# A change to a kernel

A Trainium2 kernel in raw Bass. Each change is traced through the code before it is run; then its result is given, and at the end why.

## The inputs

From the reference program:

~~~python
kernel_name = 'mk_seq_postln_d1_jaxref_r8_d602ba'
_drawn_inputs = setup_inputs
def setup_inputs(seed: int=0):
    np.random.seed(seed)
    _w = jnp.asarray
    def _L0_attn_setup():
        import jax, jax.numpy as jnp
        import numpy as np
        DIM = 128
        N_HEADS = 16
        B, T = (2, 256)
        key = jax.random.key(seed)
        ks = jax.random.split(key, 9)
        s = 1.0 / np.sqrt(DIM)
        return {'x': jax.random.normal(ks[0], (B, T, DIM), dtype=jnp.float32), 'Wq': jax.random.normal(ks[1], (DIM, DIM), dtype=jnp.float32) * s, 'bq': jnp.zeros((DIM,), dtype=jnp.float32), 'Wk': jax.random.normal(ks[2], (DIM, DIM), dtype=jnp.float32) * s, 'bk': jnp.zeros((DIM,), dtype=jnp.float32), 'Wv': jax.random.normal(ks[3], (DIM, DIM), dtype=jnp.float32) * s, 'bv': jnp.zeros((DIM,), dtype=jnp.float32), 'Wo': jax.random.normal(ks[4], (DIM, DIM), dtype=jnp.float32) * s, 'bo': jnp.zeros((DIM,), dtype=jnp.float32)}
    _L0_attn_in = _L0_attn_setup()
    def _L0_ffn_setup():
        import jax, jax.numpy as jnp
        import numpy as np
        B, S, D, E, F = (2, 128, 128, 14, 256)
        key = jax.random.key(seed)
        k0, k1, k2, k3 = jax.random.split(key, 4)
        h = jax.random.normal(k0, (B, S, D), jnp.float32)
        gate_w = jax.random.normal(k1, (E, D), jnp.float32) * 0.02
        w1 = jax.random.normal(k2, (E, D, F), jnp.float32) * (1.0 / np.sqrt(D).astype(np.float32))
        b1 = jnp.zeros((E, F), jnp.float32)
        w2 = jax.random.normal(k3, (E, F, D), jnp.float32) * (1.0 / np.sqrt(F).astype(np.float32))
        b2 = jnp.zeros((E, D), jnp.float32)
        return {'h': h, 'gate_w': gate_w, 'w1': w1, 'b1': b1, 'w2': w2, 'b2': b2}
    _L0_ffn_in = _L0_ffn_setup()
    _d = {'L0_attn_x': _L0_attn_in['x'], 'L0_attn_Wq': _L0_attn_in['Wq'], 'L0_attn_bq': _L0_attn_in['bq'], 'L0_attn_Wk': _L0_attn_in['Wk'], 'L0_attn_bk': _L0_attn_in['bk'], 'L0_attn_Wv': _L0_attn_in['Wv'], 'L0_attn_bv': _L0_attn_in['bv'], 'L0_attn_Wo': _L0_attn_in['Wo'], 'L0_attn_bo': _L0_attn_in['bo'], 'L0_ffn_gate_w': _L0_ffn_in['gate_w'], 'L0_ffn_w1': _L0_ffn_in['w1'], 'L0_ffn_b1': _L0_ffn_in['b1'], 'L0_ffn_w2': _L0_ffn_in['w2'], 'L0_ffn_b2': _L0_ffn_in['b2']}
    _x0 = _d['L0_attn_x']
    _d['L0_attn_x'] = jax.random.normal(jax.random.fold_in(jax.random.key(seed), 1), (8, 512, 128), dtype=_x0.dtype)
    del _x0
    return _d
def setup_inputs(seed=0):
    import zlib
    import numpy as np
    out = dict(_drawn_inputs(seed))
    spreads = {'L0_attn_bq': (0.0, 0.63),
     'L0_attn_bk': (0.0, 0.8),
     'L0_attn_bv': (0.0, 0.1),
     'L0_attn_bo': (0.0, 0.1),
     'L0_ffn_b1': (0.0, 0.348),
     'L0_ffn_b2': (0.0, 0.1)}
    factors = {}
    for name, (base, spread) in spreads.items():
        noise = np.random.default_rng([zlib.crc32(name.encode()), seed]).standard_normal(out[name].shape)
        drawn = base * np.exp(spread * noise) if base else spread * noise
        out[name] = jnp.asarray(drawn.astype(out[name].dtype))
    for name, factor in factors.items():
        out[name] = (out[name] * factor).astype(out[name].dtype)
    return out
~~~

## The kernel

This version passes the check below. Parts that the changes do not touch are left out, as marked.

~~~python
from contextlib import ExitStack
import concourse.bass as bass
from concourse import mybir
ALU = mybir.AluOpType
ACT = mybir.ActivationFunctionType
AX = mybir.AxisListType
F32 = mybir.dt.float32
F32R = mybir.dt.float32r
BF16 = mybir.dt.bfloat16
I32 = mybir.dt.int32
def post_ln_attention_moe(nc, x, xT, WqT, bq, WkT, bk, WvT, bv, WoT, bo, gateT, w1, b1T, w2, b2, out):
    B, T, D = x.shape
    P = 128
    H = 16
    HD = D // H
    NQ = T // P
    NG = H // 4
    E, _, F = w1.shape
    FC = F // P
    NTOK = B * T
    TILES = NTOK // P
    TOPK = 2
    REG = NTOK + P
    ROW = D + 4
    DUMP = E * REG
# ... lines 26 to 28 left out
    WR = 4
# ... lines 30 to 32 left out
    NT = NTOK * TOPK // P + E - 1
    SCALE = 1.0 / float(D) ** 0.5
# ... lines 35 to 41 stand in the diff
            return ctx.enter_context(nc.sbuf_tensor(name, shape, dt))
        def sem(name):
            return ctx.enter_context(nc.semaphore(name))
        dq = nc.dram_tensor("dq", [H, 4, HD, T], F32).ap()
        dk = nc.dram_tensor("dk", [H, 4, HD, T], F32).ap()
# ... lines 47 to 54 stand in the diff
        gate_sb = sb("gate_sb", [P, E])
        bq_sb, bk_sb, bv_sb = (sb(n, [P, 1]) for n in ("bq_sb", "bk_sb", "bv_sb"))
        bo_bc = sb("bo_bc", [P, D])
        experts = sb("experts", [P, E, WCOLS])
        b1_sb = sb("b1_sb", [P, E, FC])
        xT_sb = sb("xT_sb", [P, T])
# ... lines 61 to 67 stand in the diff
        probs = sb("probs", [P, 2, 2, 5 * T])
        oT_sb = sb("oT_sb", [P, T])
        rz = sb("rz", [P, NQ * 4])
        o_sb = sb("o_sb", [P, T])
# ... lines 72 to 75 left out
        st = sb("st", [P, NQ, 6])
        mv = sb("mv", [P, NQ, 2])
# ... lines 78 to 80 left out
        x1 = [sb("x1_first", [P, NQ, ROW]), sb("x1_second", [P, NQ, ROW])]
# ... lines 82 to 84 left out
        lg = sb("lg", [P, NQ, E])
# ... lines 86 to 95 left out
        pos = sb("pos", [P, TOPK, NQ], I32)
        slot = sb("slot", [P, TOPK, NQ])
# ... lines 98 to 118 left out
        psum = ctx.enter_context(nc.psum_tensor("psum", [P, 8, T], F32))
        ps_s = psum[:, 0:4, :].rearrange("p (s k) t -> p s k t", s=2)
        ps_t = psum[:, 4:6, :]
        ps_o = psum[:, 6, :]
        ps_m = psum[:, 7, :]
        S = {n: sem(n) for n in """
            pool_turn dve_turn sp_turn const_loaded weights_loaded experts_loaded bias_placed tab_T
            idents_ready masks_ready iota_ready const_ready kst_zeroed scratch_src scratch_set
            xT_loaded xTv_loaded x_loaded xbo_ready
            q_hi_done k_hi_done qk_stored
# ... lines 129 to 135 stand in the diff
            """.split()}
        ITEMS = ("m", "ot", "q", "k", "v", "on", "wo", "x1t", "lg", "rk")
        filled = {n: sem(n + "_filled") for n in ITEMS}
        drained = {n: sem(n + "_drained") for n in ITEMS}
        xs_loaded = [sem(f"xs_loaded_{r}") for r in range(STEP)]
        y_scattered = [sem(f"y_scattered_{r}") for r in range(STEP)]
        o_loaded = [sem(f"o_loaded_{u}") for u in range(FIN)]
# ... lines 143 to 157 stand in the diff
            return b + (c + n) // NG, (c + n) % NG
# ... lines 159 to 167 stand in the diff
        ORDER = sorted(MISC)
        def before(b, c, k):
            n = ORDER.index((c, k))
            bb = b
            for _ in range(2 * len(ORDER)):
                n -= 1
                if n < 0:
                    n, bb = len(ORDER) - 1, bb - 1
                item = MISC[ORDER[n]]
                ob, _, count = owner(bb, ORDER[n][0], item)
                if live(ob):
                    return item, count + 1
            return None
        def batches(eng, body):
            body(-1)
            body(0)
            with eng.Fori(1, B - 2) as b:
                body(b)
            body(B - 2)
            body(B - 1)
            body(B)
        def pipeline(eng, step, count, unroll, lag, lookup=None):
            def body(i, steps):
                found = [None] * (steps + LOOK)
                for r in range(steps):
                    if lookup and r % LOOK == 0:
                        engine, row, top = lookup
                        _, found[r:r + LOOK] = nc.values_load_multi_w_load_instructions(
                            tile_ei[row:row + 1, bass.ds(i * STEP + r, LOOK)], engines=(engine,),
                            min_val=0, max_val=top,
                            skip_runtime_bounds_check_because="the table's entries are clamped as they are made")
                    step(i, r, found[r])
# ... lines 200 to 205 left out
        def expert_steps(eng, step, lag, lookup=None):
# ... lines 207 to 230 left out
        def _(sp):
            def hold(s, n):
                sp.wait_ge(s, n)
                if not isinstance(n, int):
                    sp.sem_inc(S["sp_turn"], 1)
# ... lines 236 to 256 left out
            def load_stacks(b, c):
                if not (isinstance(b, int) and b == 0):
                    hold(S["st_filled"], (b - 1) * NBANK * NG + (c + 1) * NBANK)
                hold(S["qk_stored"], (b + 1) * 96)
# ... lines 261 to 268 stand in the diff
                    if live(nb):
                        if isinstance(nb, int) and nb == 0:
                            if ncg == 0:
                                sp.wait_ge(S["scratch_set"], 16 * 3)
                            sp.wait_ge(S["kst_zeroed"], ncg + 1)
                        load_stacks(nb, ncg)
                    if isinstance(b, int) and (b, c) == (-1, 2):
# ... lines 276 to 303 stand in the diff
                                         ).then_inc(S["xT_loaded"], 16)
                    if c == 1 and live(b) and live(b + 1):
                        hold(filled["v"], b + 1)
                        sp.dma_start(xTv_sb[:], xT[bass.ds(b + 1, 1)].rearrange("b d t -> (b d) t")
# ... lines 308 to 348 left out
            for u in range(FIN):
                sp.wait_ge(out_stored[u], 16 * (B // FIN))
        @block.gpsimd
# ... lines 352 to 366 stand in the diff
                pool.memset(kst[:, c].bitcast(F32), 0.0).then_inc(S["kst_zeroed"], 1)
            pool.iota(rev[:], [[0, NQ], [-1, E]], base=E, channel_multiplier=0,
# ... lines 369 to 381 left out
            def turn():
                pool.sem_inc(S["pool_turn"], 1)
# ... lines 384 to 390 left out
            def body(b):
                for c in range(NG):
                    if live(b):
                        n = (b * NG + c) * NBANK
                        for p in range(2):
                            if c == 1 and p == 1 and live(b - 1):
                                reciprocal_spread(b - 1)
                            pr = probs[:, c % 2, p, :]
                            for upto, view in (
                                    (4, pr[:, 0:4 * T].rearrange("p (n t) -> p n t", t=T)[:, :, 0:P]),
                                    (4, pr[:, 2 * T:4 * T].rearrange("p (n t) -> p n t", t=T)[:, :, 3 * P:4 * P]),
                                    (5, pr[:, 4 * T:5 * T].rearrange("p (n t) -> p n t", t=2 * P)[:, :, 0:P])):
                                pool.wait_ge(S["exp_done"], n + 5 * p + upto)
                                turn()
# ... lines 405 to 410 stand in the diff
                        pool.wait_ge(S["x_loaded"], 16 * (b + 1))
                        turn()
                        if not (isinstance(b, int) and b == 0):
                            pool.wait_ge(drained["wo"], b)
                            turn()
                        else:
# ... lines 417 to 435 stand in the diff
                pool.wait_ge(S["y_copied"], j + 1)
                pool.indirect_dma_start(
                    o_dram, bass.IndirectOffsetOnAxis(xs[:, u, D:D + 1].bitcast(I32), 0), y_sb[:, u, :], None,
                    bounds_check=TOPK * NTOK - 1, oob_is_err=False).then_inc(y_scattered[u], 16)
# ... lines 440 to 460 left out
        def _(act):
# ... lines 462 to 469 left out
            def split_hi(b, name, bias):
# ... lines 471 to 473 left out
                else:
                    act.wait_ge(S["qk_stored"], b * 96)
                act.activation(nat[name + "_hi"][:], ps_m, ACT.Identity, bias=bias[:, 0:1]
                               ).then_inc(S[name + "_hi_done"], 1)
            def body(b):
                for c in range(NG):
# ... lines 480 to 487 stand in the diff
                                act.wait_ge(S["pv_filled"], n + 1)
# ... lines 489 to 494 stand in the diff
                        if item == "m":
                            _, oc, n = owner(b, c, "m")
                            act.wait_ge(filled["m"], n + 1)
                            if not (isinstance(n, int) and n < 2):
                                act.wait_ge(S["m_rows"], 16 * (n - 1))
                            act.activation(nmrow[:, oc % 2, :], ps_m[0:16, 0:P], ACT.Copy).then_inc(drained["m"], 1)
                        if item == "q":
                            split_hi(ob, "q", bq_sb)
                        if item == "k":
                            split_hi(ob, "k", bk_sb)
# ... lines 505 to 511 stand in the diff
                            act.wait_ge(filled["on"], ob + 1)
                            if isinstance(ob, int) and ob == 0:
# ... lines 514 to 526 stand in the diff
                if tile_live(j):
                    u = j % STEP
# ... lines 529 to 531 left out
                    act.activation(xsT[:, u % 2, :], psum[:, u % 2, 0:P], ACT.Copy).then_inc(S["xsT_copied"], 1)
# ... lines 533 to 544 left out
            def fin_step(i, r, _):
# ... lines 546 to 548 left out
                for k in range(TOPK):
                    for n in range(NQ):
                        last = act.activation(diag[:, u % 2, k, n, :], ident[:], ACT.Copy,
# ... lines 552 to 556 left out
        def _(pe):
            def score_unit(b, c, u):
                n = (b * NG + c) * NUNIT + u
                if u == 0:
# ... lines 561 to 581 stand in the diff
                    pe.wait_ge(S["m_rows"], 16 * (b * NG + c + 1))
                if not (isinstance(n, int) and n < 2):
                    pe.wait_ge(S["exp_done"], n - 1)
                pair, kk = k // 5, k % 5
                for g in (2 * pair, 2 * pair + 1):
# ... lines 587 to 607 stand in the diff
                    return
                prev = before(b, c, k)
                if prev is not None:
                    pe.wait_ge(drained[prev[0]], prev[1])
# ... lines 612 to 621 stand in the diff
                    pe.wait_ge(S["xT_loaded"], 16 * (ob + 1))
                    last = pe.matmul(ps_m, (wq_sb if item == "q" else wk_sb)[:], xT_sb[:], start=True, stop=True)
                if item == "v":
# ... lines 625 to 627 left out
                    for i in range(NQ):
                        last = pe.matmul(ps_m[:, P * i:P * i + P], xTv_sb[:, P * i:P * i + P], wv_sb[:],
# ... lines 630 to 648 left out
                if item == "rk":
# ... lines 650 to 652 left out
                    for i in range(NQ):
                        for o in range(i + 1, NQ):
                            pe.matmul(ps_m[:, E * o:E * o + E], ones[:], hotb[:, i, :], start=False, stop=False,
                                      skip_group_check=True)
                        last = pe.matmul(ps_m[:, EB:EB + E], ones[:], hotb[:, i, :], start=False, stop=(i == NQ - 1),
                                         skip_group_check=True)
                last.then_inc(filled[item], 1)
            def body(b):
                for c in range(NG):
                    sb_, sc_ = ahead(b, c, 2)
# ... lines 663 to 677 stand in the diff
            pe.wait_ge(drained["rk"], B)
            pe.wait_ge(S["tab_link"], TAB_STEPS)
            pe.transpose(ps_m[0:2, 0:P], tile_tab[:], ident[:]).then_inc(S["tab_T"], 1)
# ... lines 681 to 728 left out
        def _(dve):
            def linker(s, base):
                n = [0]
                def link(ins):
                    n[0] += 1
                    ins.then_inc(s, 1)
                    dve.wait_ge(s, base + n[0])
                return link
            dve.memset(probs[0:H, 0, 0, 0:T], 0.0).then_inc(S["scratch_src"], 1)
# ... lines 738 to 756 stand in the diff
                    return
                first = isinstance(ob, int) and ob == 0
                done = drained[item]
                if item in ("q", "k"):
                    dve.wait_ge(S[item + "_hi_done"], ob + 1)
                    bias = bq_sb if item == "q" else bk_sb
                    if not first:
                        dve.wait_ge(S["qk_stored"], ob * 96)
# ... lines 765 to 798 stand in the diff
                    dve.wait_ge(S["rank_link"], 5 * ob + 1)
                    dve.tensor_tensor(nxt[:], nxt[:], ps_m[:, EB:EB + E], ALU.add).then_inc(done, 1)
# ... lines 801 to 807 stand in the diff
                    k, cur, n = (0, lg, 0) if part == 0 else (1, lg2, 6)
                    if part == 0:
                        dve.wait_ge(drained["lg"], b + 1)
# ... lines 811 to 827 left out
                if part == 5:
                    top_wait(b, 10)
                    dve.tensor_tensor(hot[1][:], rev[:], bc(top[:, 3, :]), ALU.is_equal).then_inc(link, 1)
                    top_wait(b, 11)
                    dve.tensor_tensor(hotb[:], hot[0][:], hot[1][:], ALU.add).then_inc(S["hot_ready"], 1)
                if part == 6:
                    dve.tensor_tensor(lgm[:, bass.ds(b * EB, EB)].rearrange("p (i e) -> p i e", i=NQ), lg[:],
# ... lines 835 to 847 stand in the diff
                    for k, t in ((0, tmp), (1, tm1)):
                        dve.tensor_tensor(t[:], hot[k][:], rank[:], ALU.mult).then_inc(link, 1)
                if part == 1:
                    for k, t in ((0, tmp), (1, tm1)):
                        dve.wait_ge(link, 5 * b + 2 + k)
                        dve.tensor_reduce(posf[:, k, :], t[:], AX.X, ALU.add).then_inc(link, 1)
                if part == 2:
                    dve.wait_ge(link, 5 * (b + 1))
# ... lines 856 to 867 stand in the diff
                for c in range(NG):
                    if isinstance(b, int) and b == -1 and c == 1:
                        dve.memset(ones[:], 1.0).then_inc(S["const_ready"], 1)
                        dve.memset(vst[:, :, :, HD + 1:32], 0.0).then_inc(S["const_ready"], 1)
# ... lines 872 to 893 stand in the diff
                        if (c, k) in RANK_AT and live(b - 1):
                            for part in RANK_AT[c, k]:
                                rank_part(b - 1, part)
# ... lines 897 to 964 left out
                        dve.sem_inc(S["dve_turn"], 1)
                    for n in range(NQ):
                        dve.wait_ge(S["fin_stats"], NQ * q + n + 1)
                        dve.sem_inc(S["dve_turn"], 1)
# ... lines 969 to 1005 left out
~~~

## The check

Each version is built for the chip and then run in the instruction-level simulator with its race detector on. The run must end, and the outputs must be finite and agree with the reference within bounds. A version can fail by a data race, a semaphore race, a deadlock, NaN or inf, wrong values, a read of memory that it has not written, or a refusal by the build. The simulator fills memory that was never written with NaN and refuses most reads of bytes that still belong to an earlier tile.

## Change 1, to the kernel above

~~~diff
--- before.py
+++ after.py
@@ -35,7 +35,7 @@
     EPS = 1e-5
     NEG = -1e30
     NBANK = 10
-    NUNIT = 6
+    NUNIT = 5
     EB = NQ * E
     with ExitStack() as ctx:
         def sb(name, shape, dt=F32):
@@ -47,8 +47,8 @@
         xs_dram = nc.dram_tensor("xs_dram", [DUMP + P, ROW], F32).ap()
         o_dram = nc.dram_tensor("o_dram", [TOPK * NTOK, D], F32).ap()
         ident = sb("ident", [P, P])
-        cmask = sb("cmask", [P, P])
-        identr, cmaskr = sb("identr", [P, P], F32R), sb("cmaskr", [P, 2, P], F32R)
+        hident = sb("hident", [P, 3, P], BF16)
+        hmask = sb("hmask", [P, 3, 2, P], BF16)
         tri = sb("tri", [P, P], BF16)
         ones = sb("ones", [P, P], BF16)
         wq_sb, wk_sb, wv_sb, wo_sb = (sb(n, [P, P]) for n in ("wq_sb", "wk_sb", "wv_sb", "wo_sb"))
@@ -61,7 +61,7 @@
         xTv_sb = sb("xTv_sb", [P, T])
         nat = {n: sb(n, [P, T], F32R) for n in ("q_hi", "q_lo", "k_hi", "k_lo")}
         qst = sb("qst", [P, NG, T], F32R)
-        kst = sb("kst", [P, NG, 4, T], F32R)
+        kst = sb("kst", [P, NG, 2, T], F32R)
         vst = sb("vst", [P, NQ, H, 32])
         nmax = sb("nmax", [P, NG, 16])
         nmrow = sb("nmrow", [16, 2, P], F32R)
@@ -129,7 +129,7 @@
             m_rows st_filled exp_done s_filled s_reduced masked
             pv_filled oT_copied rz_ready
             stats_ready aggr_ready vpe_ready rstd_ready x1_ready x1_ids x1b_ready xr_copied
-            top_link hot_ready rank_link pos_ready scattered
+            top_link hot_ready rank_link pos_ready scattered slot_ready
             gate_exp tab_link tables_ready padded gate_link
             xsT_filled xsT_copied w_copied h_filled gelu_done y_filled y_copied
             diag_ready summed clipped residual_added fin_stats fin_aggr fin_vpe fin_rstd fin_ready
@@ -143,15 +143,25 @@
         out_stored = [sem(f"out_stored_{u}") for u in range(FIN)]
         qk_loaded = [sem(f"qk_loaded_{c}") for c in range(NG)]
         MISC = {
-            (0, 1): "m", (0, 3): "q", (0, 5): "k", (0, 7): "v", (0, 9): "ot",
-            (1, 1): "m", (1, 2): "on", (1, 4): "wo", (1, 9): "ot",
-            (2, 1): "m", (2, 2): "x1t", (2, 4): "lg", (2, 9): "ot",
-            (3, 1): "m", (3, 3): "rk", (3, 9): "ot"}
-        LN_AT = (1, 6)
-        TOP_AT = {(2, 5): (0, 1, 2, 3), (2, 6): (4, 5), (3, 1): (6,)}
-        RANK_AT = {(3, 4): (0, 1, 2)}
-        UNIT_AT = {0: 0, 2: 1, 3: 2, 5: 3, 7: 4, 8: 5}
-        PV_AT = 5
+            (0, 0): "q", (0, 3): "m", (0, 4): "k", (0, 8): "v",
+            (1, 0): "on", (1, 2): "wo", (1, 4): "m",
+            (2, 1): "m", (2, 2): "x1t", (2, 4): "lg",
+            (3, 1): "m", (3, 3): "rk"}
+        UNIT_AT = {0: 0, 2: 1, 4: 2, 6: 3, 8: 4}
+        UNIT_PARTS = ([(0, 3, 0)], [(1, 3, 0)], [(0, 2, 0), (0, 0, 3 * P)], [(1, 2, 0), (1, 0, 3 * P)],
+                      [(0, 1, 0), (1, 1, 2 * P)])
+        UNIT_K = {u: k for k, u in UNIT_AT.items()}
+        PV_AT = {1: (0,), 3: (1,), 5: (3, 2)}
+        PV_MASKS = {0: 4, 1: 4, 3: 5, 2: 6}
+        OT_COPY_AT, OT_AT = 6, 7
+        SHARED_AT = {(0, 2): "q", (0, 6): "k", (1, 3): "wo", (2, 5): "lg", (3, 5): "rk"}
+        STATS_AT = {(1, 4): (0, 1), (1, 5): (2, 3)}
+        AGGR_AT = (1, 5)
+        LN_AT = {(1, 8): (0, 1), (1, 9): (2, 3)}
+        TOP_AT = {(2, 6): (0,), (2, 7): (1,), (2, 8): (2,), (2, 9): (3,), (3, 0): (4,), (3, 1): (5,), (3, 2): (6,)}
+        RANK_AT = {(3, 5): (0,), (3, 6): (1,), (3, 7): (2,)}
+        NTOP = 13
+        SCATTER_AT = {(3, 1): (0, 1), (0, 0): (2, 3, 4), (0, 1): (5, 6, 7)}
         def live(b):
             return not isinstance(b, int) or 0 <= b < B
         def ahead(b, c, n):
@@ -159,9 +169,6 @@
         def owner(b, c, item):
             if item == "m":
                 bb, cc = ahead(b, c, 1)
-                return bb, cc, bb * NG + cc
-            if item == "ot":
-                bb, cc = ahead(b, c, -1)
                 return bb, cc, bb * NG + cc
             bb = b + {"q": 1, "k": 1, "v": 0}.get(item, -1)
             return bb, None, bb
@@ -261,8 +268,16 @@
                 sp.dma_start(qst[:, c, :].bitcast(F32), dq.rearrange("(g c) r d t -> c g (r d) t", c=NG)[c]
                              ).then_inc(qk_loaded[c], 16)
                 for g in range(4):
-                    sp.dma_start(kst[32 * g:32 * g + 32, c, g, :].bitcast(F32),
+                    sp.dma_start(kst[32 * g:32 * g + 32, c, g % 2, :].bitcast(F32),
                                  dk[NG * g + c].rearrange("r d t -> (r d) t")).then_inc(qk_loaded[c], 16)
+            def store_parts(b, name):
+                d, hi_done = (dq, "q_hi_done") if name == "q" else (dk, "k_hi_done")
+                hi_parts, lo_part = ((0, 1), 2) if name == "q" else ((0, 2), 1)
+                hold(S[hi_done], b + 2)
+                for r in hi_parts:
+                    sp.dma_start(d[:, r], nat[name + "_hi"][:].bitcast(F32)).then_inc(S["qk_stored"], 16)
+                hold(drained[name], b + 2)
+                sp.dma_start(d[:, lo_part], nat[name + "_lo"][:].bitcast(F32)).then_inc(S["qk_stored"], 16)
             def body(b):
                 for c in range(NG):
                     nb, ncg = ahead(b, c, 3)
@@ -276,28 +291,19 @@
                         load_weights()
                     if isinstance(b, int) and (b, c) == (0, 2):
                         load_experts()
-                    for k in range(NBANK):
-                        item = MISC.get((c, k))
-                        if item == "m":
-                            ob, oc, n = owner(b, c, "m")
-                            if live(ob):
-                                hold(drained["m"], n + 1)
-                                sp.dma_start(qst[24:P:32, oc, :].bitcast(F32).rearrange("g (i q) -> g i q", i=NQ),
-                                             nmrow[:, oc % 2, :].bitcast(F32)
-                                             ).then_inc(S["m_rows"], 16)
                     if c == 0 and live(b + 1):
                         if not (isinstance(b, int) and b < 0):
                             for cc in range(NG):
                                 hold(qk_loaded[cc], (b + 1) * 80)
-                        for name, d, hi_done in (("q", dq, "q_hi_done"), ("k", dk, "k_hi_done")):
-                            hold(S[hi_done], b + 2)
-                            hi_parts, lo_part = ((0, 1), 2) if name == "q" else ((0, 2), 1)
-                            for r in hi_parts:
-                                sp.dma_start(d[:, r],
-                                             nat[name + "_hi"][:].bitcast(F32)).then_inc(S["qk_stored"], 16)
-                            hold(drained[name], b + 2)
-                            sp.dma_start(d[:, lo_part],
-                                         nat[name + "_lo"][:].bitcast(F32)).then_inc(S["qk_stored"], 16)
+                        store_parts(b, "q")
+                    ob, oc, n = owner(b, c, "m")
+                    if live(ob):
+                        hold(drained["m"], n + 1)
+                        sp.dma_start(qst[24:P:32, oc, :].bitcast(F32).rearrange("g (i q) -> g i q", i=NQ),
+                                     nmrow[:, oc % 2, :].bitcast(F32)
+                                     ).then_inc(S["m_rows"], 16)
+                    if c == 0 and live(b + 1):
+                        store_parts(b, "k")
                         if live(b + 2):
                             hold(filled["k"], b + 2)
                             sp.dma_start(xT_sb[:], xT[bass.ds(b + 2, 1)].rearrange("b d t -> (b d) t")
@@ -352,15 +358,19 @@
         def _(pool):
             pool.memset(kst[:, 0].bitcast(F32), 0.0).then_inc(S["kst_zeroed"], 1)
             pool.memset(ident[:], 0.0).then_inc(S["idents_ready"], 1)
-            pool.memset(cmask[:], 0.0).then_inc(S["masks_ready"], 1)
+            pool.memset(hmask[:], 0.0).then_inc(S["masks_ready"], 1)
             pool.memset(tri[:], 1.0).then_inc(S["masks_ready"], 1)
+            pool.memset(hident[:], 0.0).then_inc(S["masks_ready"], 1)
             pool.wait_ge(S["idents_ready"], 1)
             pool.affine_select(out=ident[:], in_=ident[:], compare_op=ALU.not_equal, fill=1.0, base=0,
                                pattern=[[-1, P]], channel_multiplier=1).then_inc(S["idents_ready"], 1)
             pool.memset(kst[:, 1].bitcast(F32), 0.0).then_inc(S["kst_zeroed"], 1)
-            pool.wait_ge(S["masks_ready"], 2)
-            pool.affine_select(out=cmask[:], in_=cmask[:], compare_op=ALU.is_ge, fill=NEG, base=0,
-                               pattern=[[-1, P]], channel_multiplier=1).then_inc(S["masks_ready"], 1)
+            pool.wait_ge(S["masks_ready"], 3)
+            pool.affine_select(out=hmask[:], in_=hmask[:], compare_op=ALU.is_ge, fill=NEG, base=-(P // 2),
+                               pattern=[[P // 2, 3], [0, 2], [-1, P]], channel_multiplier=1
+                               ).then_inc(S["masks_ready"], 1)
+            pool.affine_select(out=hident[:], in_=hident[:], compare_op=ALU.not_equal, fill=1.0, base=-(P // 2),
+                               pattern=[[P // 2, 3], [-1, P]], channel_multiplier=1).then_inc(S["masks_ready"], 1)
             pool.affine_select(out=tri[:], in_=tri[:], compare_op=ALU.is_gt, fill=0.0, base=0,
                                pattern=[[1, P]], channel_multiplier=-1).then_inc(S["masks_ready"], 1)
             for c in range(2, NG):
@@ -405,6 +415,7 @@
                                 pool.affine_select(out=view, in_=view, compare_op=ALU.is_ge, fill=0.0, base=0,
                                                    pattern=[[0, view.shape[1]], [1, P]], channel_multiplier=-1
                                                    ).then_inc(S["masked"], 1)
+                            send_rows(b, c, p)
                     if c == 1 and not live(b) and live(b - 1):
                         reciprocal_spread(b - 1)
                     if c == 2 and live(b):
@@ -417,19 +428,45 @@
                             pool.wait_ge(S["weights_loaded"], 16 * 7)
                         pool.tensor_tensor(xbo[:], xb[:], bo_bc[:].unsqueeze(1).to_broadcast([P, NQ, D]),
                                            ALU.add).then_inc(S["xbo_ready"], 1)
-                    if c == 3 and live(b - 1):
-                        pool.wait_ge(S["pos_ready"], b)
-                        turn()
-                        pool.wait_ge(S["x1_ids"], b)
-                        turn()
-                        pool.wait_ge(S["x1b_ready"], b)
-                        turn()
-                        for k in range(TOPK):
-                            for i in range(NQ):
-                                turn()
-                                pool.indirect_dma_start(
-                                    xs_dram, bass.IndirectOffsetOnAxis(pos[:, k, i:i + 1], 0), x1[k][:, i, :], None,
-                                    bounds_check=DUMP - 1).then_inc(S["scattered"], 16)
+                    if c == 2 and live(b - 1):
+                        place_ids(b - 1)
+                    if not live(b):
+                        for p in range(2):
+                            send_rows(b, c, p)
+            def place_ids(b):
+                if not (isinstance(b, int) and b == 0):
+                    pool.wait_ge(S["scattered"], b * NQ * TOPK * 16)
+                    turn()
+                    pool.wait_ge(S["slot_ready"], b)
+                    turn()
+                for k in range(TOPK):
+                    pool.tensor_copy(x1[k][:, :, D:D + 1].bitcast(I32), slot[:, k, :].unsqueeze(2)
+                                     ).then_inc(S["x1_ids"], 1)
+                pool.wait_ge(S["x1_ids"], TOPK * (b + 1))
+                turn()
+                pool.tensor_scalar(slot[:], slot[:], float(T), None, ALU.add).then_inc(S["slot_ready"], 1)
+            def send_rows(b, c, p):
+                if (c, p) not in SCATTER_AT:
+                    return
+                ob = b - 1 if c == 3 else b - 2
+                if not live(ob):
+                    return
+                if c == 3:
+                    pool.wait_ge(S["pos_ready"], ob + 1)
+                    turn()
+                    pool.wait_ge(S["x1_ids"], TOPK * (ob + 1))
+                    turn()
+                    pool.wait_ge(S["x1b_ready"], ob + 1)
+                    turn()
+                these = SCATTER_AT[c, p]
+                if c == 3 and isinstance(b, int) and b == B:
+                    these = range(TOPK * NQ)
+                for n in these:
+                    k, i = n // NQ, n % NQ
+                    turn()
+                    pool.indirect_dma_start(
+                        xs_dram, bass.IndirectOffsetOnAxis(pos[:, k, i:i + 1], 0), x1[k][:, i, :], None,
+                        bounds_check=DUMP - 1).then_inc(S["scattered"], 16)
             batches(pool, body)
             for j in range(NT):
                 u = j % STEP
@@ -480,8 +517,7 @@
                     for k in range(NBANK):
                         if live(b):
                             exp_bank(b, c, k)
-                        item = MISC.get((c, k))
-                        if k == PV_AT:
+                        if k == OT_COPY_AT:
                             ob, oc = ahead(b, c, -1)
                             if live(ob):
                                 n = ob * NG + oc
@@ -489,6 +525,10 @@
                                 if not (isinstance(n, int) and n == 0):
                                     act.wait_ge(filled["ot"], n)
                                 act.activation(oT_sb[:], ps_o, ACT.Copy).then_inc(S["oT_copied"], 1)
+                        if (c, k) == (2, 7) and live(b - 1):
+                            act.wait_ge(S["x1_ready"], NQ * b)
+                            act.activation(x1[1][:, :, 0:D], x1[0][:, :, 0:D], ACT.Copy).then_inc(S["x1b_ready"], 1)
+                        item = MISC.get((c, k - 1))
                         if item is None or not live(owner(b, c, item)[0]):
                             continue
                         ob = owner(b, c, item)[0]
@@ -505,7 +545,7 @@
                         if item == "v":
                             act.wait_ge(filled["v"], ob + 1)
                             if isinstance(ob, int) and ob == 0:
-                                act.wait_ge(S["const_ready"], 6)
+                                act.wait_ge(S["const_ready"], 4)
                             act.activation(vst[:].rearrange("p i h w -> p (i h) w")[:, :, 0:HD],
                                            ps_m.rearrange("p (n d) -> p n d", d=HD), ACT.Copy).then_inc(drained["v"], 1)
                         if item == "on":
@@ -514,13 +554,11 @@
                                 act.wait_ge(S["weights_loaded"], 16 * 7)
                             act.activation(onT_sb[:], ps_m, ACT.Identity, bias=bv_sb[:, 0:1]).then_inc(drained["on"], 1)
                         if item == "x1t":
-                            act.wait_ge(S["x1_ready"], NQ * (ob + 1))
-                            act.activation(x1[1][:, :, 0:D], x1[0][:, :, 0:D], ACT.Copy).then_inc(S["x1b_ready"], 1)
                             act.wait_ge(filled["x1t"], ob + 1)
                             act.activation(x1T_sb[:], ps_m, ACT.Copy).then_inc(drained["x1t"], 1)
             batches(act, body)
             pad_rows(act, mybir.EngineType.Activation, E // 2, E)
-            act.wait_ge(S["top_link"], 15 * B)
+            act.wait_ge(S["top_link"], NTOP * B)
             act.activation(lgm[:], lgm[:], ACT.Exp).then_inc(S["gate_exp"], 1)
             act.activation(dm[:], dm[:], ACT.Exp).then_inc(S["gate_exp"], 1)
             def step(j):
@@ -561,21 +599,27 @@
                     pe.wait_ge(qk_loaded[c], 80 * (b + 1))
                 if not (isinstance(n, int) and n < 2):
                     pe.wait_ge(S["s_reduced"], n - 1)
-                pair, kind = u // 3, u % 3
-                for h in range(2):
-                    g = 2 * pair + h
-                    parts = {0: [(3, h, 0)], 1: [(2, h, 0), (0, h, 3 * P)], 2: [(1, 0, 2 * P * h)]}[kind]
-                    for i, bank, at in parts:
-                        w = P * (i + 1)
-                        last_of_bank = kind < 2 or h == 1
-                        pe.matmul(ps_s[:, u % 2, bank, at:at + w], qst[:, c, P * i:P * i + P], kst[:, c, g, 0:w],
-                                  start=True, stop=False, skip_group_check=True)
-                    if last_of_bank:
-                        blocks = {0: ps_s[:, u % 2, h, 3 * P:T], 1: ps_s[:, u % 2, h, 2 * P:T],
-                                  2: ps_s[:, u % 2, 0, :].rearrange("p (h w) -> p h w", h=2)[:, :, P:2 * P]}[kind]
-                        mask = cmaskr[:, 0, :] if kind == 0 else cmaskr[:]
-                        last = pe.matmul(blocks, identr[:], mask, start=False, stop=True, skip_group_check=True)
-                last.then_inc(S["s_filled"], 1)
+                halves = (1, 0) if UNIT_K[u] // 5 == 0 else (0, 1)
+                for e, i, at in UNIT_PARTS[u]:
+                    for h in halves:
+                        w, rows = P * (i + 1), slice(64 * h, 64 * h + 64)
+                        pe.matmul(ps_s[:, u % 2, h, at:at + w], qst[rows, c, P * i:P * i + P], kst[rows, c, e, 0:w],
+                                  start=(at == 0), stop=False, skip_group_check=True)
+                for s in range(2):
+                    for h in halves:
+                        rows, plane = slice(64 * h, 64 * h + 64), 1 + s - h
+                        bank = ps_s[:, u % 2, h, :]
+                        if u < 2:
+                            diag_blocks = bank[:, 3 * P:T].rearrange("p (n w) -> p n w", w=P)[:, :, 64 * s:P]
+                        elif u < 4:
+                            diag_blocks = bank[:, 2 * P:T].rearrange("p (n w) -> p n w", w=P)[:, :, 64 * s:P]
+                        else:
+                            diag_blocks = bank.rearrange("p (n w) -> p n w", w=2 * P)[:, :, P + 64 * s:2 * P]
+                        blocks = diag_blocks.shape[1]
+                        last = pe.matmul(diag_blocks, hident[rows, plane, :], hmask[rows, plane, 0:blocks, 64 * s:P],
+                                         start=False, stop=(s == 1), skip_group_check=True)
+                        if s == 1:
+                            last.then_inc(S["s_filled"], 1)
             def score_bank(b, c, k):
                 n = (b * NG + c) * NBANK + k
                 if k == 0:
@@ -587,21 +631,31 @@
                     for j in range(NQ):
                         at, w = seg(g, j)
                         if at // T == kk:
-                            last = pe.matmul(ps_t[:, k % 2, at % T:at % T + w], kst[:, c, g, P * j:P * j + P],
-                                             qst[:, c, P * j:T], start=True, stop=True)
+                            last = pe.matmul(ps_t[:, k % 2, at % T:at % T + w],
+                                             kst[64 * pair:64 * pair + 64, c, g % 2, P * j:P * j + P],
+                                             qst[64 * pair:64 * pair + 64, c, P * j:T], start=True, stop=True)
                 last.then_inc(S["st_filled"], 1)
-            def pv(b, c):
+            def pv(b, c, tiles):
                 n = b * NG + c
-                pe.wait_ge(S["masked"], 6 * (n + 1))
-                pe.wait_ge(drained["v"], b + 1)
-                if not (isinstance(n, int) and n == 0):
-                    pe.wait_ge(S["oT_copied"], n)
-                for j in range(NQ):
+                pe.wait_ge(S["masked"], 6 * n + max(PV_MASKS[j] for j in tiles))
+                if 0 in tiles:
+                    pe.wait_ge(drained["v"], b + 1)
+                    if not (isinstance(n, int) and n == 0):
+                        pe.wait_ge(drained["ot"], n)
+                for j in tiles:
                     for g in range(4):
                         at, w = seg(g, j)
                         last = pe.matmul(ps_o[32 * g:32 * g + 32, P * j:T], vst[:, j, 4 * g + c, :],
-                                         probs[:, c % 2, g // 2, at:at + w], start=(j == 0), stop=(j == NQ - 1))
-                last.then_inc(S["pv_filled"], 1)
+                                         probs[:, c % 2, g // 2, at:at + w], start=(j == 0), stop=(j == 2),
+                                         skip_group_check=True)
+                if 2 in tiles:
+                    last.then_inc(S["pv_filled"], 1)
+            def turn_back(b, c):
+                n = b * NG + c
+                pe.wait_ge(S["oT_copied"], n + 1)
+                for i in range(NQ):
+                    last = pe.transpose(ps_o[:, P * i:P * i + P], oT_sb[:, P * i:P * i + P], ident[:])
+                last.then_inc(filled["ot"], 1)
             def shared(b, c, k, item):
                 ob, oc, n = owner(b, c, item)
                 if not live(ob):
@@ -612,10 +666,6 @@
                 if item == "m":
                     pe.wait_ge(S["s_reduced"], NUNIT * (n + 1))
                     last = pe.transpose(ps_m[0:16, 0:P], nmax[:, oc, :], ident[:])
-                if item == "ot":
-                    pe.wait_ge(S["oT_copied"], n + 1)
-                    for i in range(NQ):
-                        last = pe.transpose(ps_m[:, P * i:P * i + P], oT_sb[:, P * i:P * i + P], ident[:])
                 if item in ("q", "k"):
                     if isinstance(ob, int) and ob == 0:
                         pe.wait_ge(S["const_loaded"], 64)
@@ -663,15 +713,17 @@
                     pb_, pc_ = ahead(b, c, -1)
                     if isinstance(b, int) and b == -1 and c == 2:
                         pe.wait_ge(S["idents_ready"], 2)
-                        pe.wait_ge(S["masks_ready"], 4)
-                        pe.wait_ge(S["const_ready"], 6)
+                        pe.wait_ge(S["masks_ready"], 6)
+                        pe.wait_ge(S["const_ready"], 4)
                     for k in range(NBANK):
                         if live(b):
                             score_bank(b, c, k)
                         if k in UNIT_AT and live(sb_):
                             score_unit(sb_, sc_, UNIT_AT[k])
-                        if k == PV_AT and live(pb_):
-                            pv(pb_, pc_)
+                        if k in PV_AT and live(pb_):
+                            pv(pb_, pc_, PV_AT[k])
+                        if k == OT_AT and live(pb_):
+                            turn_back(pb_, pc_)
                         if (c, k) in MISC:
                             shared(b, c, k, MISC[(c, k)])
             batches(pe, body)
@@ -738,19 +790,38 @@
             dve.memset(probs[0:H, 1, 0, 0:T], 1.0).then_inc(S["scratch_src"], 1)
             def reduce_unit(b, c, u):
                 n = (b * NG + c) * NUNIT + u
-                dve.wait_ge(S["s_filled"], n + 1)
-                pair, kind = u // 3, u % 3
+                dve.wait_ge(S["s_filled"], 2 * n + 2)
                 ps = ps_s[:, u % 2]
-                mx = nmax[:, c, :].rearrange("p (g i) -> p g i", g=4)[:, 2 * pair:2 * pair + 2, :]
-                if kind == 0:
-                    todo = [(mx[:, :, 3], ps[:, :, :])]
-                elif kind == 1:
-                    todo = [(mx[:, :, 2], ps[:, :, 0:3 * P]), (mx[:, :, 0], ps[:, :, 3 * P:T])]
+                mx = nmax[:, c, :].rearrange("p (h e i) -> p h e i", h=2, e=2)
+                if u < 2:
+                    todo = [(mx[:, :, u, 3], ps)]
+                elif u < 4:
+                    todo = [(mx[:, :, u - 2, 2], ps[:, :, 0:3 * P]), (mx[:, :, u - 2, 0], ps[:, :, 3 * P:T])]
                 else:
-                    todo = [(mx[:, :, 1], ps[:, 0, :].rearrange("p (h w) -> p h w", h=2))]
+                    todo = [(mx[:, :, :, 1], ps.rearrange("p h (e w) -> p h e w", e=2))]
                 for o, i in todo:
                     last = dve.tensor_reduce(o, i, AX.X, ALU.max, negate=True)
                 last.then_inc(S["s_reduced"], 1)
+            def normalise(b, c):
+                n = b * NG + c
+                dve.wait_ge(filled["ot"], n + 1)
+                if c == 0 and not (isinstance(b, int) and b == 0):
+                    dve.wait_ge(filled["on"], b)
+                turned = ps_o.rearrange("p (n w) -> p n w", w=32)
+                dve.reciprocal(rz[:].unsqueeze(2), turned[:, :, HD:HD + 1]).then_inc(S["rz_ready"], 1)
+                dve.wait_ge(S["rz_ready"], n + 1)
+                o = o_sb[:].rearrange("p (n c d) -> p n c d", c=NG, d=HD)[:, :, c, :]
+                dve.tensor_tensor(o, turned[:, :, 0:HD], rz[:].unsqueeze(2).to_broadcast([P, NQ * 4, HD]),
+                                  ALU.mult).then_inc(drained["ot"], 1)
+            def statistics(b, rows):
+                dve.wait_ge(drained["wo"], b + 1)
+                for i in rows:
+                    dve.bn_stats(st[:, i, :], y[:, i, :]).then_inc(S["stats_ready"], 1)
+            def aggregates(b):
+                for i in range(NQ):
+                    dve.wait_ge(S["stats_ready"], NQ * b + i + 1)
+                    dve.sem_inc(S["dve_turn"], 1)
+                    dve.bn_aggr(mv[:, i, :], st[:, i, :]).then_inc(S["aggr_ready"], 1)
             def shared(b, c, item):
                 ob, oc, n = owner(b, c, item)
                 if not live(ob):
@@ -765,34 +836,17 @@
                     dve.scalar_tensor_tensor(out=nat[item + "_lo"][:], in0=ps_m, scalar=bias[:, 0:1],
                                              in1=nat[item + "_hi"][:].bitcast(F32), op0=ALU.add,
                                              op1=ALU.subtract).then_inc(done, 1)
-                if item == "ot":
-                    dve.wait_ge(filled["ot"], n + 1)
-                    if oc == 0 and not first:
-                        dve.wait_ge(filled["on"], ob)
-                    pv = ps_m.rearrange("p (n w) -> p n w", w=32)
-                    dve.reciprocal(rz[:].unsqueeze(2), pv[:, :, HD:HD + 1]).then_inc(S["rz_ready"], 1)
-                    dve.wait_ge(S["rz_ready"], n + 1)
-                    o = o_sb[:].rearrange("p (n c d) -> p n c d", c=NG, d=HD)[:, :, oc, :]
-                    dve.tensor_tensor(o, pv[:, :, 0:HD], rz[:].unsqueeze(2).to_broadcast([P, NQ * 4, HD]),
-                                      ALU.mult).then_inc(done, 1)
                 if item == "wo":
                     dve.wait_ge(filled["wo"], ob + 1)
                     dve.wait_ge(S["xbo_ready"], ob + 1)
                     dve.tensor_tensor(y[:].rearrange("p i d -> p (i d)"), ps_m,
                                       xbo[:].rearrange("p i d -> p (i d)"), ALU.add).then_inc(done, 1)
-                    dve.wait_ge(done, ob + 1)
-                    for i in range(NQ):
-                        dve.bn_stats(st[:, i, :], y[:, i, :]).then_inc(S["stats_ready"], 1)
-                    for i in range(NQ):
-                        dve.wait_ge(S["stats_ready"], NQ * ob + i + 1)
-                        dve.sem_inc(S["dve_turn"], 1)
-                        dve.bn_aggr(mv[:, i, :], st[:, i, :]).then_inc(S["aggr_ready"], 1)
                 if item == "lg":
                     dve.wait_ge(filled["lg"], ob + 1)
                     dve.tensor_copy(lg[:].rearrange("p i e -> p (i e)"), ps_m[:, 0:EB]).then_inc(done, 1)
                 if item == "rk":
                     dve.wait_ge(filled["rk"], ob + 1)
-                    dve.wait_ge(S["top_link"], 15 * (ob + 1))
+                    dve.wait_ge(S["top_link"], NTOP * (ob + 1))
                     dve.tensor_tensor(rank[:], ps_m[:, 0:EB].rearrange("p (i e) -> p i e", i=NQ),
                                       nxt[:].unsqueeze(1).to_broadcast([P, NQ, E]), ALU.add
                                       ).then_inc(S["rank_link"], 1)
@@ -801,7 +855,7 @@
             def bc(a):
                 return a.unsqueeze(2).to_broadcast([P, NQ, E])
             def top_wait(b, n):
-                dve.wait_ge(S["top_link"], 15 * b + n)
+                dve.wait_ge(S["top_link"], NTOP * b + n)
             def top_part(b, part):
                 link = S["top_link"]
                 if part in (0, 3):
@@ -835,13 +889,6 @@
                                       bc(top[:, 0, :]), ALU.subtract).then_inc(link, 1)
                     dve.tensor_tensor(dm[:, bass.ds(b * NQ, NQ)], top[:, 2, :], top[:, 0, :], ALU.subtract
                                       ).then_inc(link, 1)
-                    if not (isinstance(b, int) and b == 0):
-                        dve.wait_ge(S["top_link"], 15 * b)
-                    dve.tensor_copy(x1[0][:, :, D:D + 1].bitcast(I32), slot[:, 0, :].unsqueeze(2)).then_inc(link, 1)
-                    dve.tensor_copy(x1[1][:, :, D:D + 1].bitcast(I32), slot[:, 1, :].unsqueeze(2)
-                                    ).then_inc(S["x1_ids"], 1)
-                    dve.wait_ge(S["x1_ids"], b + 1)
-                    dve.tensor_scalar(slot[:], slot[:], float(T), None, ALU.add).then_inc(link, 1)
             def rank_part(b, part):
                 link = S["rank_link"]
                 if part == 0:
@@ -856,12 +903,12 @@
                     if not (isinstance(b, int) and b == 0):
                         dve.wait_ge(S["scattered"], b * NQ * TOPK * 16)
                     dve.tensor_copy(pos[:], posf[:]).then_inc(S["pos_ready"], 1)
-            def layernorm_rows(b):
+            def layernorm_rows(b, rows):
                 if not (isinstance(b, int) and b == 0):
                     dve.wait_ge(S["scattered"], b * NQ * TOPK * 16)
                     dve.wait_ge(S["xr_copied"], 16 * b)
                 dve.wait_ge(S["rstd_ready"], b + 1)
-                for i in range(NQ):
+                for i in rows:
                     dve.tensor_scalar(x1[0][:, i, 0:D], y[:, i, :], mv[:, i, 0:1], rstd[:, i:i + 1],
                                       ALU.subtract, ALU.mult).then_inc(S["x1_ready"], 1)
             def body(b):
@@ -872,22 +919,24 @@
                         dve.memset(vst[:, :, :, HD:HD + 1], 1.0).then_inc(S["const_ready"], 1)
                         dve.memset(x1[0][:, :, D:ROW], 0.0)
                         dve.memset(x1[1][:, :, D:ROW], 0.0)
-                        dve.wait_ge(S["idents_ready"], 2)
-                        dve.tensor_copy(identr[:], ident[:]).then_inc(S["const_ready"], 1)
-                        dve.wait_ge(S["masks_ready"], 4)
-                        dve.tensor_copy(cmaskr[:], cmask[:].unsqueeze(1).to_broadcast([P, 2, P])
-                                        ).then_inc(S["const_ready"], 1)
                     if isinstance(b, int) and b == B - 2 and c == 1:
                         dve.wait_ge(S["weights_loaded"], 16 * 7)
                         dve.tensor_copy(experts[:, :, B1_AT:W2_AT], b1_sb[:]).then_inc(S["bias_placed"], 1)
                     sb_, sc_ = ahead(b, c, 2)
+                    pb_, pc_ = ahead(b, c, -1)
                     for k in range(NBANK):
                         if k in UNIT_AT and live(sb_):
                             reduce_unit(sb_, sc_, UNIT_AT[k])
-                        if (c, k) in MISC:
-                            shared(b, c, MISC[(c, k)])
-                        if (c, k) == LN_AT and live(b - 1):
-                            layernorm_rows(b - 1)
+                        if k == OT_AT and live(pb_):
+                            normalise(pb_, pc_)
+                        if (c, k) in SHARED_AT:
+                            shared(b, c, SHARED_AT[(c, k)])
+                        if (c, k) in STATS_AT and live(b - 1):
+                            statistics(b - 1, STATS_AT[c, k])
+                        if (c, k) == AGGR_AT and live(b - 1):
+                            aggregates(b - 1)
+                        if (c, k) in LN_AT and live(b - 1):
+                            layernorm_rows(b - 1, LN_AT[c, k])
                         if (c, k) in TOP_AT and live(b - 1):
                             for part in TOP_AT[c, k]:
                                 top_part(b - 1, part)
~~~

### Trace

1. The hunks, in order.
   - `NUNIT` goes from 6 to 5.
   - `identr`/`cmaskr` give way to bf16 `hident [P,3,P]` and `hmask [P,3,2,P]`.
   - `kst` shrinks from four planes to two; semaphore `slot_ready` is new.
   - The schedule tables are rewritten; "ot" leaves `MISC` and `owner`.
   - SP: `kst` loads use `g % 2`; stores are split as `store_parts`, with the m-row DMA between q and k.
   - Pool: the masks are rebuilt; `place_ids` and `send_rows` are new.
   - ACT: item work moves one k later, the oT copy goes to k=6 and the x1 copy to (2,7); `const_ready` becomes 4.
   - PE: `score_unit` works in 64-row halves on banks 0-3, `score_bank` reads 64 rows, `pv` is split by tiles, and `turn_back` goes into `ps_o` (bank 6).
   - DVE: `reduce_unit`, `normalise`, `statistics`, `aggregates`, split LN, `NTOP = 13`.

2. Mask contents. The `hident` condition value is -64 + 64·plane + p - j, so the 1 sits at j = p + 64(plane-1). `plane = 1 + s - h` gives: h=0,s=0 plane 1, rows 0-63 to queries 0-63; h=0,s=1 plane 2 to queries 64-127; h=1,s=0 plane 0, rows 64-127 to queries 0-63; h=1,s=1 plane 1 to queries 64-127. `hmask` holds NEG where that query is below w. For s=1 only columns 64-127 are touched, and columns 0-63 need no mask there. This is correct. `masks_ready` counts three memsets, then three selects, which makes 6; PE waits for 6 before its first unit. Closed.

3. `const_ready`: the two increments on `identr` and `cmaskr` go away, so 6 becomes 4. `top_link`: the two `.then_inc(link, 1)` lines removed from part 6 take 15 to 13 = `NTOP`. Both agree.

4. `kst` packing: g=0 goes to rows 0-31 plane 0, g=1 to rows 32-63 plane 1, g=2 to rows 64-95 plane 0, g=3 to rows 96-127 plane 1. Reading rows 64·pair..+64 in plane g%2 finds that head's 32 rows and 32 zeros from the memset. `qst` rows of the other head meet zeros. Correct.

5. Does a 64-row matmul collide with another row tile in one bank? The Trainium skill's PSUM page says two TensorE writes from different row tiles may not enter one bank × quadrant together. In `score_unit` both the score and the mask matmuls for half h write `ps_s[:, u % 2, h]` from rows 64h, so each bank sees one row tile. In `score_bank`, k=4 (pair 0) uses bank 4 and k=5 (pair 1) uses bank 5; bank 5's previous write was k=3, released by `exp_done`. Closed.

6. Start flags: `start=(at == 0)`. For u=2 the matmul at 0 clears the bank's bits, and the one at 384 has them clear and overwrites. For u=4, at=0 and then at=256 behave alike. Masks accumulate over written columns. Closed.

7. `s_filled` rises by 2 per unit, one per half, and the DVE waits for `2 * n + 2`: unit 0 waits 2, unit 4 waits 10. Each half's increment is on its last matmul. The read side is correct.

8. The write side: is a slot free when it is rewritten? The lines are `n = (b * NG + c) * NUNIT + u`, `pe.wait_ge(S["s_reduced"], n - 1)` and the destination `ps_s[:, u % 2, h, ...]`. Waiting for n-1 means units 0..n-2 are reduced, which protects a slot last used by unit n-2. With six units, u%2 = n%2 always. With five, by hand for the first blocks:
   - n=0,u=0 slot 0; n=1,u=1 slot 1; n=2,u=2 slot 0 (waits 1); n=3,u=3 slot 1 (waits 2); n=4,u=4 slot 0 (waits 3, so unit 2 is reduced). All right.
   - n=5,u=0 slot 0, waits 4: units 0-3 are reduced. The last user of slot 0 is unit 4, which needs 5.
   - n=6,u=1 slot 1, waits 5; its last user was unit 3. Right again.
   - n=10,u=0 slot 0, waits 9; its last user is unit 9 (u=4), which needs 10. The gap repeats at each block boundary.

9. Does anything else order unit 4's reduction before unit 5? The first occurrence is PE at b=-1: unit 4 is issued at (c=2, k=8), unit 5 at (c=3, k=0). `score_bank` is skipped because b=-1 is not live, and `pv` and `turn_back` are skipped as well. No `MISC` item falls at (2,9), and (3,0) holds none. At u == 0 the wait is `qk_loaded[c]` at 80 for block (0,1), raised by SP loads that depend on `qk_stored` and zeroing, not on the DVE reduction of unit 4. The "m" wait `NUNIT * (n + 1)`, which would give 5, first comes at (3,1), after unit 5 has been issued in the k loop. So nothing orders it.

10. The other side: DVE `reduce_unit` for u=4 reads `ps = ps_s[:, u % 2]`, banks 0 and 1, in `ps.rearrange("p h (e w) -> p h e w", e=2)`. PE may already be writing unit 5's `start=True` matmul into those banks. No semaphore path joins read and write: a PSUM write-after-read race, and also the TensorE-write/VectorE-read pair in one bank × quadrant that the Trainium skill's PSUM page names as a collision. In a middle batch the boundary has `score_bank` waits on `exp_done`, which come from ACT and earlier blocks, and still no wait on that reduction.

11. Remaining places. `pv` for block n waits `drained["ot"] >= n`, so `ps_o` is free of the earlier transposes. Tile 0 starts the bank and tile 2, issued last, raises `pv_filled`. `oT_sb` is rewritten only after `filled["ot"] >= n`. Closed.

12. Deadlock: PE k=5 (pv), ACT k=6 (copy), PE k=7 (turn_back), DVE k=7 (normalise) run forward. SP's order q store, m rows, k store follows ACT's q at k=1, m at k=4, k at k=5. No cycle is found. `place_ids` at c=2 waits for scatters issued by (0,1), earlier on Pool. `layernorm_rows` for the next batch also waits on them.

13. Weighing: the new operands are legal as far as the printed lines show, and the mask algebra is right. The fault is the parity break of `u % 2` against the unit count with `NUNIT = 5`. It is met before the first block's softmax work, at unit 5 on PE against unit 4 on DVE, and the missing order holds on every schedule. The forecast is a data race in `ps_s` slot 0.

Verdict before the run: it fails with a data race (chance of passing: 4 in 100).

### Result

The version failed with a data race.

~~~text
PsumBankConflict: PSUM bank conflict (core 0): PE WRITE(psum) and the earlier DVE READ(psum) both use PSUM bank 1, partitions 0-31, and nothing orders them: the earlier instruction is DVE instruction #16 and engine PE is only synchronized with DVE instructions through #15.
Prior Instruction I-6274 : DVE TensorReduce wait:S[s_filled]>=10 out=[dt.float32@nmax_set+1:[[64, 128], [4, 4]]] in=[dt.float32@psum_set:[[4096, 128], [256, 4], [1, 256]]] op=AluOpType.max axis=AxisListType.X negate=True  update:S[s_reduced]++1
Current Instruction I-3297 :  PE Matmult wait:S[s_reduced]>=4 out=[dt.float32@psum_set+512:[[4096, 128], [1, 512]]] in=[dt.float32r@kst_set+263168:[[4096, 64], [1, 512]], dt.float32r@qst_set+131968:[[2048, 64], [1, 128]]] start_tensor_calc=True stop_tensor_calc=False tile_size=(64, 128) tile_position=(64, 0) 
~~~

## Trying a fix

Steps 8 to 10 found the fault: DVE #16, waiting `s_filled` >= 10, reads unit 4's banks, while PE, waiting `s_reduced` >= 4, writes unit 5 at offset 512, bank 1. The slot must follow the running count on both sides; `(c * NUNIT + u) % 2` does, since a batch has 20 units. A second slip is mended too: in the `Fori`, `send_rows` takes `live(b - 2)` as true at b = 1.

~~~diff
--- before.py
+++ after.py
@@ -189,5 +189,6 @@
             body(-1)
             body(0)
-            with eng.Fori(1, B - 2) as b:
+            body(1)
+            with eng.Fori(2, B - 2) as b:
                 body(b)
             body(B - 2)
@@ -600,14 +601,15 @@
                 if not (isinstance(n, int) and n < 2):
                     pe.wait_ge(S["s_reduced"], n - 1)
+                side = (c * NUNIT + u) % 2
                 halves = (1, 0) if UNIT_K[u] // 5 == 0 else (0, 1)
                 for e, i, at in UNIT_PARTS[u]:
                     for h in halves:
                         w, rows = P * (i + 1), slice(64 * h, 64 * h + 64)
-                        pe.matmul(ps_s[:, u % 2, h, at:at + w], qst[rows, c, P * i:P * i + P], kst[rows, c, e, 0:w],
+                        pe.matmul(ps_s[:, side, h, at:at + w], qst[rows, c, P * i:P * i + P], kst[rows, c, e, 0:w],
                                   start=(at == 0), stop=False, skip_group_check=True)
                 for s in range(2):
                     for h in halves:
                         rows, plane = slice(64 * h, 64 * h + 64), 1 + s - h
-                        bank = ps_s[:, u % 2, h, :]
+                        bank = ps_s[:, side, h, :]
                         if u < 2:
                             diag_blocks = bank[:, 3 * P:T].rearrange("p (n w) -> p n w", w=P)[:, :, 64 * s:P]
@@ -792,5 +794,5 @@
                 n = (b * NG + c) * NUNIT + u
                 dve.wait_ge(S["s_filled"], 2 * n + 2)
-                ps = ps_s[:, u % 2]
+                ps = ps_s[:, (c * NUNIT + u) % 2]
                 mx = nmax[:, c, :].rearrange("p (h e i) -> p h e i", h=2, e=2)
                 if u < 2:
~~~

Slots now alternate without a break, so the wait for `n - 1` reductions covers the slot's last user, and no wait changes. With batch 1 outside the loop, `live(-1)` is false and no six scatters go out before `pos` is written; the `scattered` counts then hold. The peel lengthens every engine's program. Risks are in left-out parts: the 13 counts of `top_link`, the first write of `slot` before Pool reads it, or another order that the early failure hid. Chance of passing: 77 in 100.

The patched version passed the check.

The passing run confirms the patch as a whole. The slot index cures the bank conflict with no wait added, so the overlap and the five-unit packing stay. The `body(1)` hunk mends the spurious scatters and gives up only a shorter program. Neither hunk was run alone, so the need for `body(1)` rests on the code, and the patched version was not run on a chip. The printed lines show no other place to mend.

## Why change 1 failed

The deciding rule is that two engines in one PSUM bank and quadrant need an order; it is in the message and on the Trainium skill's PSUM page. That page says an actual overlap raises `PSUM_COLLISION` and mostly gives the reader wrong data, so a chip is exposed to harm; this version was not run on one. With `NUNIT = 6`, `u % 2` equalled `n % 2`, and that protected the passing kernel.

The second rule is that a test on a batch index must also hold for the loop's first value. `live` accepts every loop index, and no printed item before the change reached two batches back under it, so a `Fori` that starts at 1 was safe. `send_rows` reaches back two, so without a guard at run time the loop has to start at 2.

The trace in hindsight. The forecast was right. Step 8 decided it, and step 9 excluded any other order, the "m" wait of 5 coming at (3,1), after unit 5. Steps 11 to 13 miss a second fault, so step 13's single fault is incomplete. In `send_rows`, `ob = b - 2` is tested by `live(ob)`, so with `eng.Fori(1, B - 2)` the pass b=1 would issue six scatters for batch -1 before `pos` is first written, and would raise `scattered` too early. Step 3 checks only the difference of two in `const_ready`, since part of its full count lies in left-out lines. The doubts closed in steps 2, 4, 5, 11 and 12 concern lines that the patched version keeps, apart from the slot index in `score_unit` and the loop bounds in `batches`, and it passed the simulator check.

To carry over. When the number of units per block changes, check that a slot picked from the index within the block still follows the parity of the running count that its reuse wait assumes, above all across the block boundary. When work reaches one batch further back, check the loop's first pass as well.
